# A change to a kernel

A Trainium2 kernel in Tile for eight cores. Each change is traced through the code before it is run; then its result is given, and at the end why.

## The inputs

From the reference program:

~~~python
kernel_name = 'mk_decoder_postln_d1_seqx_r4_000eb5'
~~~

The reference program's inputs, by name, type and shape, before any split over the cores:

~~~text
x: bfloat16 [1, 2048, 256]
ctx_1024: bfloat16 [1, 1601, 256]
L0_attn_Wq: bfloat16 [256, 512]
L0_attn_Wk: bfloat16 [256, 512]
L0_attn_Wv: bfloat16 [256, 512]
L0_attn_Wo: bfloat16 [512, 256]
L0_attn_bo: bfloat16 [256]
L0_xattn_Wq: bfloat16 [256, 256]
L0_xattn_bq: bfloat16 [256]
L0_xattn_Wk: bfloat16 [256, 256]
L0_xattn_bk: bfloat16 [256]
L0_xattn_Wv: bfloat16 [256, 256]
L0_xattn_bv: bfloat16 [256]
L0_xattn_Wo: bfloat16 [256, 256]
L0_xattn_bo: bfloat16 [256]
L0_ffn_gate_w: bfloat16 [16, 256]
L0_ffn_w1: bfloat16 [16, 128, 256]
L0_ffn_w3: bfloat16 [16, 128, 256]
L0_ffn_w2: bfloat16 [16, 256, 128]
L0_ffn_sw1: bfloat16 [128, 256]
L0_ffn_sw3: bfloat16 [128, 256]
L0_ffn_sw2: bfloat16 [256, 128]
~~~

## The kernel

This version passes the check below. Parts that the changes do not touch are left out, as marked.

~~~python
from concourse import bass, mybir
from concourse.masks import make_identity
BF = mybir.dt.bfloat16
F16 = mybir.dt.float16
F32 = mybir.dt.float32
I32 = mybir.dt.int32
ALU = mybir.AluOpType
ACT = mybir.ActivationFunctionType
AX = mybir.AxisListType
ENG = mybir.EngineType
GROUPS = [list(range(8))]
P = 128
NH = 16
HD = 16
NK = 1601
NCH = 13
EPS = 1e-5
SAFE_LO = 1e-25
SAFE_HI = 1e25
def input_shard_spec():
    c = ("core_a", "core_b", "hbm")
    return {
        "x": (None, c, None),
        "L0_ffn_w1": (c, None, None),
        "L0_ffn_w3": (c, None, None),
        "L0_ffn_w2": (c, None, None),
        "L0_attn_Wo": (("core_a", "core_b"), "hbm"),
    }
def kernel(tc, ins, outs):
# ... lines 30 to 40 left out
    ):
        def big(name):
            return ps_s.tile([P, 1024], F32, name=name, tag="s")
        def misc(name, shape=(P, 512), dt=F32):
            return ps_m.tile(list(shape), dt, name=name, tag="m")
        def sb(name, shape, dt):
            return cst.tile(list(shape), dt, name=name)
# ... lines 48 to 67 left out
        def wload(eng, dst, key):
            eng.dma_start(out=dst[:], in_=ins[key].rearrange("(a p) f -> p a f", p=P))
# ... lines 70 to 101 left out
        KVW = 2 * 192 + 2 * NH * 17
# ... lines 103 to 123 left out
        nc.vector.tensor_copy(ident16[:], ident[:])
        identf = sb("identf", [P, P], F32)
        def layernorm_tail(st, rs):
            mv = wk.tile([P, 2], F32, name="mv", tag="mv")
            y = wk.tile([P, 1], F32, name="y", tag="y")
            hv = wk.tile([P, 1], F32, name="hv", tag="hv")
            nc.vector.bn_aggr(mv[rs, :], st[rs, :])
            nc.vector.tensor_scalar(hv[rs, :], mv[rs, 1:2], EPS, None, ALU.add)
            nc.gpsimd.tensor_tensor(y[rs, :], hv[rs, :], mhalf[rs, 0:1], ALU.pow)
            return mv, y
        def layernorm_parts(src, rs):
            st = wk.tile([P, 6], F32, name="st", tag="st")
            nc.vector.bn_stats(st[rs, :], src)
            return layernorm_tail(st, rs)
        man = tc.manual_schedule(engines={ENG.PE, ENG.Activation, ENG.DVE, ENG.SP, ENG.Pool})
        man.__enter__()
        pw = big("pwarm")
        for _ in range(6):
            nc.tensor.matmul(pw[:, 0:512], warm[:, 0:P], warm[:], start=True, stop=True)
        xT = sb("xT", [P, 2, 256], BF)
        pt = misc("pxT", (P, 2, 256), BF)
# ... lines 145 to 150 left out
        vv = sb("vv", [P, 2, 512], F16)
        pk = big("pk")
        pv = big("pv")
        for dst, w in ((pk, wak), (pv, wav)):
            for t in range(2):
# ... lines 156 to 163 left out
        KTL = sb("KTL", [P, 2, 65], F16)
# ... lines 165 to 169 left out
        pcs = [ps_o.tile([P, 260], F32, name="pcA", tag="o"), ps_y.tile([P, 260], F32, name="pcB", tag="y")]
# ... lines 171 to 200 left out
        KVg = cst.tile([P, 8, KVW], F16, name="KVg", tag="KVg")
        KTg = KVg[:, :, 0:384].rearrange("p r (h f) -> p r h f", h=2)
        vg = KVg[:, :, 384:KVW].rearrange("p r (u h e) -> p r u h e", u=2, h=NH)
        eq = cst.tile([P, 2, 512], F32, name="eq", tag="eq")
        qn = sb("qn", [P, 2, 512], F16)
        qT = sb("qT", [P, 4, 256], F16)
        NDEN = 49
        den = sb("den", [P, NDEN], F32)
        sq = den[:, 0:16].rearrange("p (t h) -> p t h", t=2)
        rq = sb("rq", [P, 2, 8], F32)
        pq = big("pq")
        for t in range(2):
            for a in range(2):
# ... lines 214 to 216 left out
        def eqv(t):
            return eq[:, t, :].rearrange("p (h d) -> p h d", h=8)
        def qsum(t):
            nc.vector.tensor_reduce(sq[:, t, :], eqv(t), AX.X, ALU.add)
            nc.vector.reciprocal(rq[:, t, :], sq[:, t, :])
        def qmul(t):
            nc.vector.tensor_tensor(qn[:, t, :].rearrange("p (h d) -> p h d", h=8), eqv(t),
                                    rq[:, t, :].unsqueeze(2).to_broadcast([P, 8, 64]), ALU.mult)
        def qtrans(t):
            pt = misc("pqT", (P, 4, P), F16)
            for j in range(4):
                nc.tensor.transpose(pt[:, j, :], qn[:, t, j * P:(j + 1) * P], ident16[:])
            nc.scalar.copy(qT[:, :, t * P:(t + 1) * P], pt[:])
# ... lines 230 to 246 left out
        rs = sb("rs", [P, 1], F32)
# ... lines 248 to 253 left out
        for h in range(2):
            hs = slice(h * 64, h * 64 + 64)
            nc.tensor.matmul(pG[hs, 0:P], cs[hs, 0:64], wos32[hs, :], start=True, stop=True)
        nc.vector.tensor_scalar(g16[:], pG[:, 0:P], rs[:], 0.125, ALU.mult, ALU.mult)
        Gall = sb("Gall", [P, 8, P], F16)
# ... lines 259 to 273 left out
        KB = sb("KB", [P, 2, 4, P], F16)
        vB = sb("vB", [P, 4, NH, 17], F16)
        def warmup(tile, c, w=512):
            for _ in range(c):
                nc.tensor.matmul(tile[:, 0:w], warm[:, 0:P], warm[:, 0:w], start=True, stop=True)
        pwd = big("pwarm2")
        ptl = misc("ptl", (P, 2, P), BF)
        for a in range(2):
# ... lines 282 to 288 left out
        for t in range(2):
            pa = (ps_o, ps_y)[t].tile([P, 256], F32, name="pa%d" % t, tag="oy"[t])
            nc.tensor.matmul(pa[:], ident[:], xs[:, t, :], start=True, stop=False)
            nc.tensor.matmul(pa[:], ones[0:1, :], bob[0:1, :], start=False, stop=False)
            pas.append(pa)
        qtrans(1)
        x1 = sb("x1", [P, 2, 256], F32)
        x16 = sb("x16", [P, 2, 256], F16)
        x1T = sb("x1T", [P, 2, 2, P], F16)
        QT = sb("QT", [P, 2, 2, P], F16)
        Qm = cst.tile([P, 4, 2, 8, 64], F16, name="Qm", tag="Qm")
        def attn1(t):
            for j in range(4):
                nc.tensor.matmul(pas[t][:], qT[:, j, t * P:(t + 1) * P],
                                 Gall[:, 2 * j:2 * j + 2, :].rearrange("p r f -> p (r f)"), start=False, stop=j == 3)
        def post1c(t):
            pt = misc("px1T", (P, 2, P), F16)
            for a in range(2):
                nc.tensor.transpose(pt[:, a, :], x16[:, t, a * P:(a + 1) * P], ident16[:])
            nc.vector.tensor_copy(x1T[:, t, :, :], pt[:])
        def qproj(t):
            pq = misc("pQT")
            for hf in range(2):
                for a in range(2):
                    nc.tensor.matmul(pq[:, hf * P:(hf + 1) * P], wxq[:, a, hf * P:(hf + 1) * P], x1T[:, t, a, :], start=a == 0, stop=a == 1)
            for hf in range(2):
                nc.vector.tensor_scalar(QT[:, t, hf, :], pq[:, hf * P:(hf + 1) * P], biasf[:, 0, hf:hf + 1], None, ALU.add)
        def qmask(i, eng):
            t, u = divmod(i, 2)
            for hf in range(2):
                eng.tensor_tensor(Qm[:, i, hf, :, :], mask[:], QT[:, t, hf, u * 64:(u + 1) * 64].unsqueeze(1).to_broadcast([P, 8, 64]), ALU.mult)
        def xapply(t, mv, y):
            nc.vector.tensor_scalar(x1[:, t, :], pas[t][:], mv[:, 0:1], y[:], ALU.subtract, ALU.mult)
            nc.gpsimd.tensor_tensor(x1[:, t, :], x1[:, t, :], crb[:], ALU.add)
        attn1(0)
        attn1(1)
# ... lines 325 to 338 left out
        nc.vector.tensor_tensor(crow[:], pr[0:1, 0:256], bxo[:], ALU.add)
        warmup(pwd, 5)
        nc.vector.tensor_scalar(x16[:, 0, :], pas[0][:], mva[:, 0:1], ya[:], ALU.subtract, ALU.mult)
        post1c(0)
# ... lines 343 to 353 left out
        prb = misc("prb")
        nc.tensor.matmul(prb[:, 0:256], ones[0:1, :], crow[:], start=True, stop=True)
        nc.scalar.copy(crb[:], prb[:, 0:256])
        xapply(0, mva, ya)
# ... lines 358 to 368 left out
        def prep_gen():
# ... lines 370 to 382 left out
            yield
            nc.vector.tensor_copy(identf[:], ident[:])
            pt = misc("pg", (P, 2, 16), BF)
            for a in range(2):
# ... lines 387 to 390 left out
            yield
            with tc.collective(replica_groups=GROUPS, shared_outs=[xwall[:]], sems=1) as cc:
                (recv,) = cc.sems
                cc.remote_dma_broadcast_einops(xwall[:], xw[:], remote_sem=recv, repeat="R p f -> S p R f")
                cc.wait_inc(recv, 16, acquire=[xwall[:]])
        ob = sb("ob", [P, 2, 256], F16)
        S2 = den[:, 16:48].rearrange("p (i h) -> p i h", i=4)
        def extract(i, acc):
            t, u = divmod(i, 2)
            us = slice(u * 64, u * 64 + 64)
            rc = S2[:, i, :]
            nc.vector.reciprocal(rc[0:64, :], acc[0:64, :, 16])
            nc.vector.reciprocal(rc[64:128, :], acc[64:128, :, 33])
            obv = ob[:, t, :].rearrange("p (j h d) -> p j h d", h=2, d=HD)
            for h in range(2):
                hs = slice(h * 64, h * 64 + 64)
                nc.vector.tensor_tensor(obv[us, :, h, :], acc[hs, :, 17 * h:17 * h + 16],
                                        rc[hs, :].unsqueeze(2).to_broadcast([64, 8, HD]), ALU.mult)
        yfree = {"free": True}
        uses = []
        def wt(e):
            return wall[:, e // 2, (e % 2) * 768:(e % 2) * 768 + 768] if e < 16 else wsh[:, :]
        def spare(name, shape=(P, 512), dt=F32):
            if yfree["free"]:
                return ps_y.tile(list(shape), dt, name=name, tag="y")
            return misc(name, shape, dt)
        def moe_gen(t, p0, p1, name, sink, ne=2, state=None):
            rs = slice(p0, p1)
            n = p1 - p0
            state = {} if state is None else state
            yield
            pt = spare("poT", (P, 2, n), F16)
            for a in range(2):
                nc.tensor.transpose(pt[:, a, :], ob[rs, t, a * P:(a + 1) * P], ident16[rs, rs])
            obT = wk.tile([P, 2, n], F16, name="obT" + name, tag="obT")
            nc.vector.tensor_copy(obT[:], pt[:])
            yield
            yield
            pa = spare("pa2")
            for a in range(2):
                nc.tensor.matmul(pa[rs, 0:256], obT[:, a, :], wxo[:, a, :], start=a == 0, stop=a == 1)
            r2 = wk.tile([P, 256], F32, name="r2", tag="r" + name)
            nc.vector.tensor_tensor(r2[rs, :], pa[rs, 0:256], x1[rs, t, :], ALU.add)
            mv, y = layernorm_parts(r2[rs, :], rs)
            yield
            yield
            yield
            yield
            x2 = wk.tile([P, 256], F32, name="x2", tag="x2")
            nc.vector.tensor_scalar(x2[rs, :], r2[rs, :], mv[rs, 0:1], y[rs, :], ALU.subtract, ALU.mult)
            yield
            yield
            pt = misc("px2T", (P, 2, n))
            for a in range(2):
                nc.tensor.transpose(pt[:, a, :], x2[rs, a * P:(a + 1) * P], identf[rs, rs])
            x2Tf = wk.tile([P, 2, n], F32, name="x2Tf" + name, tag="x2Tf")
            nc.vector.tensor_copy(x2Tf[:], pt[:])
            x2T = wk.tile([P, 2, n], F16, name="x2T" + name, tag="x2T")
            nc.gpsimd.tensor_copy(x2T[:], x2Tf[:])
            yield
            yield
            pg = misc("pgl")
            for a in range(2):
                nc.tensor.matmul(pg[rs, 0:16], x2Tf[:, a, :], gT[:, a, :], start=a == 0, stop=a == 1)
            lg = wk.tile([P, 16], F32, name="lg", tag="lg")
            nc.vector.tensor_copy(lg[rs, :], pg[rs, 0:16])
            m8 = wk.tile([P, 8], F32, name="m8", tag="m8")
            nc.vector.max(m8[rs, :], lg[rs, :])
            nm = wk.tile([P, 1], F32, name="nm", tag="nm")
            nc.vector.tensor_scalar(nm[rs, :], m8[rs, 0:1], -1.0, None, ALU.mult)
            nc.vector.memset(m8[rs, 4:8], 3.0e38)
            rep = wk.tile([P, 16], F32, name="rep", tag="rep")
            nc.vector.match_replace(rep[rs, :], m8[rs, :], lg[rs, :], -3.0e38)
            groups = [list(range(e, min(e + ne, 17))) for e in range(0, 17, ne)]
            G = len(groups)
            w = ne * n
            hs, ths = {}, {}
            sl = wk.tile([P, 17, n], BF, name="sl", tag="sl")
            Bs = wk.tile([P, 16, n], F16, name="Bs" + name, tag="Bs")
            cw = wk.tile([P, 16], F16, name="cw", tag="cw")
            def hmm(g):
                ph = misc("ph")
                for i, e in enumerate(groups[g]):
                    W = wt(e)
                    for k in range(2):
                        for a in range(2):
                            nc.tensor.matmul(ph[:, k * w + i * n:k * w + (i + 1) * n], W[:, k * 256 + a * P:k * 256 + (a + 1) * P],
                                             x2T[:, a, :], start=a == 0, stop=a == 1)
                hs[g] = ph
            def tanh(g):
                m = len(groups[g]) * n
                ths[g] = wk.tile([P, 256], BF, name="th", tag="th")
                nc.scalar.activation(ths[g][:, 0:m], hs[g][:, 0:m], ACT.Tanh, scale=0.5)
            def flat(tile, g):
                return tile[:, groups[g][0]:groups[g][-1] + 1, :].rearrange("p e q -> p (e q)")
            def act(g):
                m = len(groups[g]) * n
                nc.vector.scalar_tensor_tensor(flat(sl, g), ths[g][:, 0:m], 1.0, hs[g][:, 0:m], ALU.add, ALU.mult)
                nc.vector.tensor_tensor(flat(sl, g), flat(sl, g), hs[g][:, w:w + m], ALU.mult)
            def spread():
                pcw = ps_y.tile([16, n], F16, name="pcw", tag="y")
                nc.tensor.transpose(pcw[:], cw[rs, :], ident16[rs, rs])
                cwT = wk.tile([16, n], F16, name="cwT", tag="cwT")
                nc.vector.tensor_copy(cwT[:], pcw[:])
                uses.append(0)
                dr = nc.dram_tensor("cw_%s%d" % (name, len(uses)), [16, n], F16)
                nc.sync.dma_start(out=dr[:, :], in_=cwT[:])
                nc.sync.dma_start(out=Bs[:].rearrange("p e q -> p (e q)"),
                                  in_=dr[:, :].rearrange("e q -> (e q)").rearrange("(o f) -> o f", o=1).to_broadcast([P, 16 * n]))
            yield
            yield
            hmm(0)
            yield
            for g in range(G):
                if g == 1:
                    el = wk.tile([P, 16], F32, name="el", tag="el")
                    nc.scalar.activation(el[rs, :], lg[rs, :], ACT.Exp, bias=nm[rs, :])
                tanh(g)
                yield
                if g == 1:
                    s4 = wk.tile([P, 1], F32, name="s4", tag="s4")
                    sel = wk.tile([P, 16], F32, name="sel", tag="sel")
                    nc.vector.scalar_tensor_tensor(sel[rs, :], rep[rs, :], -2.9e38, el[rs, :], ALU.is_le, ALU.mult, accum_out=s4[rs, :])
                    nc.vector.reciprocal(s4[rs, :], s4[rs, :])
                    nc.vector.tensor_scalar(cw[rs, :], sel[rs, :], s4[rs, :], None, ALU.mult)
                act(g)
                if g + 1 < G:
                    hmm(g + 1)
                if g == 2:
                    while not yfree["free"]:
                        yield
                        yield
                    spread()
                yield
            yfree["free"] = False
            py = ps_y.tile([P, 256], F32, name="py", tag="y")
            pyT = py[:, 0:2 * n].rearrange("p (a q) -> p a q", a=2)
            quads = [list(range(e, min(e + 4, 17))) for e in range(0, 17, 4)]
            for c in range(len(quads) + 1):
                yield
                if c > 0:
                    for e in quads[c - 1]:
                        for a in range(2):
                            nc.tensor.matmul(pyT[:, a, :], wt(e)[:, 512 + a * P:512 + (a + 1) * P], sl[:, e, :],
                                             start=(e == 0 and a == 0), stop=e == 16, skip_group_check=True)
                if c < 4:
                    v = sl[:, 4 * c:4 * c + 4, :]
                    nc.vector.tensor_tensor(v, v, Bs[:, 4 * c:4 * c + 4, :], ALU.mult)
                yield
            yT = wk.tile([P, 2, n], BF, name="yT" + name, tag="yT")
            nc.scalar.copy(yT[:], pyT)
            yfree["free"] = True
            state["py_free"] = True
            yield
            yield
            pz = spare("pz", (P, 256), BF)
            for a in range(2):
                nc.tensor.transpose(pz[0:n, a * P:(a + 1) * P], yT[:, a, :], ident[:])
            state["pz"] = True
            yield
            r3 = wk.tile([P, 256], F32, name="r3", tag="r" + name)
            nc.vector.tensor_tensor(r3[rs, :], pz[0:n, 0:256], x2[rs, :], ALU.add)
            st = wk.tile([P, 6], F32, name="st3", tag="st")
            nc.vector.bn_stats(st[rs, :], r3[rs, :])
            yield
            mv, y = layernorm_tail(st, rs)
            yield
            yield
            yo = wk.tile([P, 256], BF, name="yo", tag="yo")
            nc.vector.tensor_scalar(yo[rs, :], r3[rs, :], mv[rs, 0:1], y[rs, :], ALU.subtract, ALU.mult)
            sink(t, rs, name, yo)
            yield
        def moe_tail(t, p0, p1, name, sink):
            rs = slice(p0, p1)
            n = p1 - p0
            pt = misc("poT", (P, 2, n), F16)
            for a in range(2):
                nc.tensor.transpose(pt[:, a, :], ob[rs, t, a * P:(a + 1) * P], ident16[rs, rs])
            obT = w1.tile([P, 2, n], F16, name="obT" + name, tag="obT")
            nc.vector.tensor_copy(obT[:], pt[:])
            pa = big("pa2")
            nc.tensor.matmul(pa[rs, 0:256], identf[rs, rs], x1[rs, t, :], start=True, stop=False)
            yield
            for a in range(2):
                nc.tensor.matmul(pa[rs, 0:256], obT[:, a, :], wxo[:, a, :], start=False, stop=a == 1)
            mv, y = layernorm_parts(pa[rs, 0:256], rs)
            yield
            x2 = w1.tile([P, 256], F32, name="x2", tag="x2")
            nc.vector.tensor_scalar(x2[rs, :], pa[rs, 0:256], mv[rs, 0:1], y[rs, :], ALU.subtract, ALU.mult)
            pt = misc("px2T", (P, 2, n))
            for a in range(2):
                nc.tensor.transpose(pt[:, a, :], x2[rs, a * P:(a + 1) * P], identf[rs, rs])
            yield
            x2Tf = w1.tile([P, 2, n], F32, name="x2Tf" + name, tag="x2Tf")
            nc.vector.tensor_copy(x2Tf[:], pt[:])
            x2T = w1.tile([P, 2, n], F16, name="x2T" + name, tag="x2T")
            nc.scalar.copy(x2T[:], pt[:])
            pg = misc("pgl")
            for a in range(2):
                nc.tensor.matmul(pg[rs, 0:16], x2Tf[:, a, :], gT[:, a, :], start=a == 0, stop=a == 1)
            groups = [list(range(8)), [16], list(range(8, 12)), list(range(12, 16))]
            phs = [big("phA"), ps_o.tile([P, 256], F32, name="phS", tag="o"), None, None]
            phs[2] = phs[3] = big("phB")
            off1 = [0, 0, 0, 512]
            off3 = [512, n, 256, 768]
            def hmm(g):
                for i, e in enumerate(groups[g]):
                    W = wt(e)
                    for k, o in enumerate((off1[g], off3[g])):
                        for a in range(2):
                            nc.tensor.matmul(phs[g][:, o + i * n:o + (i + 1) * n], W[:, k * 256 + a * P:k * 256 + (a + 1) * P],
                                             x2T[:, a, :], start=a == 0, stop=a == 1)
            def cols(g):
                return len(groups[g]) * n
            sls = [w1.tile([P, cols(g)], BF, name="slt%d" % g, tag="slt%d" % g) for g in range(4)]
            acs = [w1.tile([P, cols(g)], BF, name="act%d" % g, tag="act%d" % g) for g in range(4)]
            def silu(g):
                nc.scalar.activation(sls[g][:], phs[g][:, off1[g]:off1[g] + cols(g)], ACT.Silu)
            hmm(0)
            yield
            lg = w1.tile([P, 16], F32, name="lg", tag="lg")
            m8 = w1.tile([P, 8], F32, name="m8", tag="m8")
            nm = w1.tile([P, 1], F32, name="nm", tag="nm")
            rep = w1.tile([P, 16], F32, name="rep", tag="rep")
            th = w1.tile([P, 16], F32, name="th", tag="th")
            el = w1.tile([P, 16], F32, name="el", tag="el")
            cw = w1.tile([P, 17], F16, name="cw", tag="cwt")
            s4 = w1.tile([P, 1], F32, name="s4", tag="s4")
            rs4 = w1.tile([P, 1], F32, name="rs4", tag="rs4")
            nc.vector.max(m8[rs, :], pg[rs, 0:16])
            nc.vector.tensor_scalar(nm[rs, :], m8[rs, 0:1], -0.5, None, ALU.mult)
            nc.vector.tensor_copy(lg[rs, :], pg[rs, 0:16])
            nc.vector.memset(m8[rs, 4:8], 3.0e38)
            nc.vector.match_replace(rep[rs, :], m8[rs, :], lg[rs, :], -3.0e38)
            nc.scalar.activation(th[rs, :], lg[rs, :], ACT.Tanh, bias=nm[rs, :], scale=0.5)
            silu(0)
            hmm(1)
            hmm(2)
            silu(1)
            yield
            nc.vector.tensor_scalar(el[rs, :], th[rs, :], -1.0, 1.0, ALU.mult, ALU.add)
            nc.vector.reciprocal(el[rs, :], el[rs, :])
            nc.vector.scalar_tensor_tensor(el[rs, :], th[rs, :], 1.0, el[rs, :], ALU.add, ALU.mult)
            nc.vector.scalar_tensor_tensor(cw[rs, 0:16], rep[rs, :], -2.9e38, el[rs, :], ALU.is_le, ALU.mult, accum_out=s4[rs, :])
            nc.vector.tensor_copy(cw[rs, 16:17], s4[rs, :])
            hmm(3)
            silu(2)
            pbs = [misc("pbA"), misc("pbB")]
            Bs = w1.tile([P, 17, n], F16, name="Bs" + name, tag="Bst")
            for e in list(range(8)) + [16] + list(range(8, 16)):
                dst = pbs[e // 8][:, (e % 8) * n:(e % 8 + 1) * n] if e < 16 else phs[1][:, 128:128 + n]
                nc.tensor.matmul(dst, cw[rs, e:e + 1].to_broadcast([n, P]), ident16[rs, rs], start=True, stop=True)
            nc.scalar.copy(Bs[:, 0:8, :].rearrange("p e q -> p (e q)"), pbs[0][:])
            nc.scalar.copy(Bs[:, 16, :], phs[1][:, 128:128 + n])
            silu(3)
            nc.scalar.copy(Bs[:, 8:16, :].rearrange("p e q -> p (e q)"), pbs[1][:])
            py = ps_y.tile([P, 256], F32, name="py", tag="y")
            def dve(stage, g):
                if stage == 1:
                    nc.vector.tensor_tensor(sls[g][:], sls[g][:], phs[g][:, off3[g]:off3[g] + cols(g)], ALU.mult)
                else:
                    e0 = groups[g][0]
                    nc.vector.tensor_tensor(acs[g][:], sls[g][:], Bs[:, e0:e0 + len(groups[g]), :].rearrange("p e q -> p (e q)"), ALU.mult)
                    for i, e in enumerate(groups[g]):
                        nc.tensor.matmul(py[rs, :], acs[g][:, i * n:(i + 1) * n], wt(e)[:, 512:768], start=e == 0, stop=e == 15)
            for stage, g in ((1, 0), (1, 1), (1, 2), (2, 0), (2, 1), (2, 2), (1, 3)):
                dve(stage, g)
                if (stage, g) == (1, 1):
                    yield
            nc.vector.tensor_scalar(rs4[rs, :], s4[rs, :], 0.5, None, ALU.mult)
            nc.vector.reciprocal(rs4[rs, :], rs4[rs, :])
            dve(2, 3)
            yield
            r3 = w1.tile([P, 256], F32, name="r3", tag="r" + name)
            nc.vector.scalar_tensor_tensor(r3[rs, :], py[rs, :], rs4[rs, :], x2[rs, :], ALU.mult, ALU.add)
            mv, y = layernorm_parts(r3[rs, :], rs)
            yield
            yo = w1.tile([P, 256], BF, name="yo", tag="yo")
            nc.vector.tensor_scalar(yo[rs, :], r3[rs, :], mv[rs, 0:1], y[rs, :], ALU.subtract, ALU.mult)
            sink(t, rs, name, yo)
            yield
        oview = out[0].rearrange("(r p t) c -> p r t c", r=8, t=2)
        yalls = [sb("yall%d" % t, [P, 8, 256], BF) for t in range(2)]
        def gather_out(t, rs, name, yo):
            yall = yalls[t]
            with tc.collective(replica_groups=GROUPS, shared_outs=[yall[rs]], sems=1) as cc:
                (recv,) = cc.sems
                cc.remote_dma_broadcast_einops(yall[rs], yo[rs, :], remote_sem=recv, repeat="R p f -> S p R f")
                cc.wait_inc(recv, 16, acquire=[yall[rs]])
            nc.sync.dma_start(out=oview[rs, :, t, :], in_=yall[rs])
        ORDER = [12] + list(range(12))
        units = [(i, j) for i in range(4) for j in ORDER]
        def kl(j, hf):
            if j < 8:
                return KTg[:, j, hf, 0:P]
            if j < 12:
                return KB[:, hf, j - 8, :]
            return KTL[:, hf, :]
        def vr(j, q):
            v = vg[:, j, 0, 2 * q:2 * q + 2, :] if j < 8 else vB[:, j - 8, 2 * q:2 * q + 2, :] if j < 12 else vL[0:65, 2 * q:2 * q + 2, :]
            return v.rearrange("p h e -> p (h e)")
        pes = {}
        accs = {}
        def score(k):
            i, j = units[k]
            n = P if j < 12 else 65
            ps = big("sc")
            for hf in range(2):
                nc.tensor.matmul(ps[0:n, hf * 512:(hf + 1) * 512], kl(j, hf),
                                 Qm[:, i, hf, :, :].rearrange("p h q -> p (h q)"), start=True, stop=True)
            pe = pp.tile([P, NH, 64], BF, name="pe", tag="pe")
            nc.scalar.activation(pe[0:n].rearrange("p h q -> p (h q)"), ps[0:n, :], ACT.Exp, scale=0.25)
            pes[k] = pe
        def pvmm(k):
            i, j = units[k]
            n = P if j < 12 else 65
            if j == ORDER[0]:
                accs[i] = ps_o.tile([P, 8, 34], F32, name="acc", tag="o")
            for q in range(8):
                nc.tensor.matmul(accs[i][:, q, :], pes[k][0:n, 2 * q:2 * q + 2, :].rearrange("p h q -> p (h q)"),
                                 vr(j, q),
                                 start=(j == ORDER[0] and q == 0), stop=j == ORDER[-1], skip_group_check=True)
        prep = prep_gen()
        bg = []
        def step(gs):
            for g in list(gs):
                try:
                    next(g)
                except StopIteration:
                    if g in bg:
                        bg.remove(g)
        state = {"py_free": False}
        N = len(units)
        score(0)
        score(1)
        for k in range(N):
            step(bg)
            if k + 2 < N:
                score(k + 2)
            pvmm(k)
            i, j = units[k]
            if j == ORDER[-1]:
                extract(i, accs[i])
            if k == N - 1:
                tail = moe_tail(1, 64, 128, "t", gather_out)
                next(tail)
            step(bg)
            step([prep])
            if j == ORDER[-1]:
                if i < 3:
                    bg.append(moe_gen(i // 2, (i % 2) * 64, (i % 2) * 64 + 64, "ab"[i % 2], gather_out, ne=2 if i < 2 else 3, state=state if i == 2 else None))
        dummy = w1.tile([P, 1], F32, name="dummy", tag="dummy")
        nc.scalar.activation(dummy[:], warm[:, 0:1], ACT.Silu)
        def flags():
            nc.vector.tensor_scalar(okg[:], den[:], SAFE_LO, None, ALU.is_ge)
            nc.vector.scalar_tensor_tensor(okg[:], den[:], SAFE_HI, okg[:], ALU.is_le, ALU.mult)
            nc.vector.tensor_reduce(cnt[:], okg[:].unsqueeze(1).to_broadcast([P, 2, NDEN]), AX.X, ALU.add)
            with tc.collective(replica_groups=GROUPS, shared_outs=[cntall[:]], sems=1) as cc:
                (recv,) = cc.sems
                cc.remote_dma_broadcast_einops(cntall[:], cnt[:], remote_sem=recv, repeat="R p f -> S p R f")
                cc.wait_inc(recv, 16, acquire=[cntall[:]])
        def bgs(c):
            for _ in range(2 * c):
                step(bg)
        okg = sb("okg", [P, NDEN], F32)
        cnt = sb("cnt", [P, 2], F32)
        cntall = sb("cntall", [P, 8, 2], F32)
        bad = sb("bad", [1, 1], I32)
        next(tail)
        bgs(3)
        next(tail)
        bgs(1)
        next(tail)
        flags()
        bgs(2)
        next(tail)
        while "pz" not in state:
            step(bg)
        step(bg)
        step(bg)
        next(tail)
        while bg:
            step(bg)
        for _ in tail:
            pass
        pb = misc("pbad")
        nc.tensor.matmul(pb[0:1, 0:16], onesf[:, 0:1], cntall[:].rearrange("p r f -> p (r f)"), start=True, stop=True)
        tot = wk.tile([1, 1], F32, name="tot", tag="tot")
        nc.vector.tensor_reduce(tot[:], pb[0:1, 0:16], AX.X, ALU.add)
        nc.vector.tensor_scalar(bad[:], tot[:], float(2 * 8 * P * NDEN) - 0.5, None, ALU.is_lt)
        vbad = nc.values_load(bad[0:1, 0:1], min_val=0, max_val=1)
        man.__exit__(None, None, None)
        def exact():
            def fb(name, shape, dt=F32):
                return cst.tile(list(shape), dt, name="fb_" + name)
            wxq32, wxo_ = fb("wxq32", [P, 2, 256]), wxo
            nc.vector.tensor_copy(wxq32[:], wxq[:])
            maskc = fb("maskc", [P, 8])
            nc.vector.tensor_copy(maskc[:], mask[:, :, 0])
            xTa = cst.tile([P, 2, 16, P], BF, name="fb_xTa", tag="Qm")
            for i in range(16):
                r, t = divmod(i, 2)
                pt = misc("fxT", (P, 2, P), BF)
                for a in range(2):
                    nc.tensor.transpose(pt[:, a, :], xwall[:, r, t * 256 + a * P:t * 256 + (a + 1) * P], ident[:])
                nc.vector.tensor_copy(xTa[:, :, i, :], pt[:])
            K32 = fb("K32", [P, 2, NCH, P])
            V32 = cst.tile([P, NCH, 256], F32, name="fb_V32", tag="KVg")
            for j in range(NCH):
                n = P if j < 12 else 65
                cf = wk.tile([P, 256], BF, name="fcf", tag="yo")
                if n < P:
                    nc.vector.memset(cf[:], 0.0)
                nc.sync.dma_start(out=cf[0:n, :], in_=cin[j * P:j * P + n, :])
                pt = misc("fcT", (P, 2, P), BF)
                for a in range(2):
                    nc.tensor.transpose(pt[:, a, :], cf[:, a * P:(a + 1) * P], ident[:])
                cfT = wk.tile([P, 2, P], BF, name="fcfT", tag="th")
                nc.vector.tensor_copy(cfT[:], pt[:])
                pk = misc("fK")
                for hf in range(2):
                    for a in range(2):
                        nc.tensor.matmul(pk[:, hf * P:(hf + 1) * P], wxk[:, a, hf * P:(hf + 1) * P], cfT[:, a, :], start=a == 0, stop=a == 1)
                for hf in range(2):
                    nc.vector.tensor_scalar(K32[:, hf, j, :], pk[:, hf * P:(hf + 1) * P], biasf[:, 1, hf:hf + 1], None, ALU.add)
                pv = misc("fV")
                for a in range(2):
                    nc.tensor.matmul(pv[:, 0:256], cfT[:, a, :], wxv[:, a, :], start=a == 0, stop=a == 1)
                nc.vector.tensor_copy(V32[:, j, :], pv[:, 0:256])
            G32 = cst.tile([P, 4, 256], F32, name="fb_G32", tag="eq")
            kT = fb("kT", [P, 2048])
            c32 = fb("c32", [P, P])
            wo32 = fb("wo32", [P, 256])
            kst = fb("kst", [P, 4])
            xTf = xTa[:].rearrange("p a i q -> p a (i q)")
            for j in range(4):
                js = slice(j * P, (j + 1) * P)
                for g in range(4):
                    pk = misc("fk")
                    for a in range(2):
                        nc.tensor.matmul(pk[:], wak[:, a, js], xTf[:, a, g * 512:(g + 1) * 512], start=a == 0, stop=a == 1)
                    nc.vector.tensor_copy(kT[:, g * 512:(g + 1) * 512], pk[:])
                nc.vector.tensor_reduce(kst[:, 0:1], kT[:], AX.X, ALU.max)
                nc.vector.tensor_scalar(kst[:, 1:2], kst[:, 0:1], -1.0, None, ALU.mult)
                nc.scalar.activation(kT[:], kT[:], ACT.Exp, bias=kst[:, 1:2])
                nc.vector.tensor_reduce(kst[:, 2:3], kT[:], AX.X, ALU.add)
                nc.vector.reciprocal(kst[:, 3:4], kst[:, 2:3])
                pcx = ps_o.tile([P, P], F32, name="fpc", tag="o")
                for i in range(16):
                    pe = misc("fe")
                    nc.tensor.transpose(pe[:, 0:P], kT[:, i * P:(i + 1) * P], identf[:])
                    for a in range(2):
                        nc.tensor.matmul(pe[:, P:2 * P], xTa[:, a, i, :], wav[:, a, js], start=a == 0, stop=a == 1)
                    ev = wk.tile([P, 2 * P], F32, name="fev", tag="r")
                    nc.vector.tensor_copy(ev[:], pe[:, 0:2 * P])
                    nc.tensor.matmul(pcx[:], ev[:, P:2 * P], ev[:, 0:P], start=i == 0, stop=i == 15)
                nc.vector.tensor_copy(c32[:], pcx[:])
                nc.vector.tensor_copy(wo32[:].rearrange("p (w f) -> p w f", w=2), xwall[:, 2 * j:2 * j + 2, 512:640])
                pg = misc("fg")
                for h in range(2):
                    hs = slice(h * 64, h * 64 + 64)
                    nc.tensor.matmul(pg[hs, 0:256], c32[hs, hs], wo32[hs, :], start=True, stop=True)
                nc.vector.tensor_scalar(G32[:, j, :], pg[:, 0:256], kst[:, 3:4], 0.125, ALU.mult, ALU.mult)
            xbf = fb("xbf", [P, 256], BF)
            x32 = fb("x32", [P, 256])
            xTi = fb("xTi", [P, 2, P], BF)
            q32 = fb("q32", [P, 8, 64])
            qst = fb("qst", [P, 3, 8])
            qT32 = fb("qT32", [P, 4, P])
            x1f = fb("x1f", [P, 256])
            x1T32 = fb("x1T32", [P, 2, P])
            QT32 = fb("QT32", [P, 2, P])
            Qh = fb("Qh", [P, P])
            pf = kT[:, 0:NCH * P]
            hst = fb("hst", [P, 8])
            K32f = K32[:].rearrange("p h j q -> p h (j q)")
            ALLR = slice(0, P)
            with tc.For_i(0, 8, 1) as r:
                for t in range(2):
                    nc.vector.tensor_copy(xbf[:], xwall[:, bass.ds(r, 1), t * 256:(t + 1) * 256].rearrange("p o c -> p (o c)"))
                    nc.vector.tensor_tensor(x32[:], xbf[:], bob[:], ALU.add)
                    pt = misc("fxi", (P, 2, P), BF)
                    for a in range(2):
                        nc.tensor.transpose(pt[:, a, :], xbf[:, a * P:(a + 1) * P], ident[:])
                    nc.vector.tensor_copy(xTi[:], pt[:])
                    pq = misc("fq")
                    for a in range(2):
                        nc.tensor.matmul(pq[:], xTi[:, a, :], waq[:, a, :], start=a == 0, stop=a == 1)
                    pqv = pq[:].rearrange("p (h d) -> p h d", h=8)
                    nc.vector.tensor_reduce(qst[:, 0, :], pqv, AX.X, ALU.max)
                    nc.vector.tensor_tensor(q32[:], pqv, qst[:, 0, :].unsqueeze(2).to_broadcast([P, 8, 64]), ALU.subtract)
                    nc.scalar.activation(q32[:], q32[:], ACT.Exp)
                    nc.vector.tensor_reduce(qst[:, 1, :], q32[:], AX.X, ALU.add)
                    nc.vector.reciprocal(qst[:, 2, :], qst[:, 1, :])
                    nc.vector.tensor_tensor(q32[:], q32[:], qst[:, 2, :].unsqueeze(2).to_broadcast([P, 8, 64]), ALU.mult)
                    pt = misc("fqT", (P, 4, P))
                    for j in range(4):
                        nc.tensor.transpose(pt[:, j, :], q32[:, 2 * j:2 * j + 2, :].rearrange("p h d -> p (h d)"), identf[:])
                    nc.vector.tensor_copy(qT32[:], pt[:])
                    pa = misc("fa")
                    for j in range(4):
                        nc.tensor.matmul(pa[:, 0:256], qT32[:, j, :], G32[:, j, :], start=j == 0, stop=j == 3)
                    r1 = wk.tile([P, 256], F32, name="fr1", tag="r")
                    nc.vector.tensor_tensor(r1[:], pa[:, 0:256], x32[:], ALU.add)
                    mv, y = layernorm_parts(r1[:], ALLR)
                    nc.vector.tensor_scalar(x1f[:], r1[:], mv[:, 0:1], y[:], ALU.subtract, ALU.mult)
                    nc.vector.tensor_tensor(x1[:, t, :], x1f[:], crb[:], ALU.add)
                    pt = misc("fx1", (P, 2, P))
                    for a in range(2):
                        nc.tensor.transpose(pt[:, a, :], x1f[:, a * P:(a + 1) * P], identf[:])
                    nc.vector.tensor_copy(x1T32[:], pt[:])
                    pq = misc("fQ", (P, 2, P))
                    for hf in range(2):
                        for a in range(2):
                            nc.tensor.matmul(pq[:, hf, :], wxq32[:, a, hf * P:(hf + 1) * P], x1T32[:, a, :], start=a == 0, stop=a == 1)
                    for hf in range(2):
                        nc.vector.tensor_scalar(QT32[:, hf, :], pq[:, hf, :], biasf[:, 0, hf:hf + 1], None, ALU.add)
                    for h in range(NH):
                        hf = h // 8
                        nc.vector.tensor_scalar(Qh[:], QT32[:, hf, :], maskc[:, h % 8:h % 8 + 1], None, ALU.mult)
                        s0, s1 = big("fs0"), big("fs1")
                        for c in range(2):
                            nc.tensor.matmul(s0[:, c * 512:(c + 1) * 512], Qh[:], K32f[:, hf, c * 512:(c + 1) * 512], start=True, stop=True)
                        nc.tensor.matmul(s1[:, 0:512], Qh[:], K32f[:, hf, 1024:1536], start=True, stop=True)
                        nc.tensor.matmul(s1[:, 512:577], Qh[:], K32f[:, hf, 1536:1601], start=True, stop=True)
                        nc.vector.tensor_reduce(hst[:, 0:1], s0[:], AX.X, ALU.max)
                        nc.vector.tensor_reduce(hst[:, 1:2], s1[:, 0:577], AX.X, ALU.max)
                        nc.vector.tensor_tensor(hst[:, 2:3], hst[:, 0:1], hst[:, 1:2], ALU.max)
                        nc.vector.tensor_scalar(hst[:, 3:4], hst[:, 2:3], -0.25, None, ALU.mult)
                        nc.scalar.activation(pf[:, 0:1024], s0[:], ACT.Exp, bias=hst[:, 3:4], scale=0.25)
                        nc.scalar.activation(pf[:, 1024:1601], s1[:, 0:577], ACT.Exp, bias=hst[:, 3:4], scale=0.25)
                        nc.vector.tensor_reduce(hst[:, 4:5], pf[:, 0:1601], AX.X, ALU.add)
                        nc.vector.reciprocal(hst[:, 5:6], hst[:, 4:5])
                        po = ps_o.tile([P, HD], F32, name="fpo", tag="o")
                        for g in range(4):
                            w = 4 if g < 3 else 1
                            n = P if g < 3 else 65
                            pt = misc("fp", (P, 4, P))
                            for c in range(w):
                                j = 4 * g + c
                                nc.tensor.transpose(pt[0:n, c, :], pf[:, j * P:j * P + n], identf[:])
                            pT = wk.tile([P, 4, P], F32, name="fpT", tag="fpT")
                            nc.vector.tensor_copy(pT[0:n, 0:w, :], pt[0:n, 0:w, :])
                            for c in range(w):
                                j = 4 * g + c
                                nc.tensor.matmul(po[:], pT[0:n, c, :], V32[0:n, j, h * HD:(h + 1) * HD], start=j == 0, stop=j == NCH - 1)
                        nc.vector.tensor_scalar(ob[:, t, h * HD:(h + 1) * HD], po[:], hst[:, 5:6], None, ALU.mult)
                    def store(t, rs, name, yo):
                        nc.sync.dma_start(out=oview[rs, bass.ds(r, 1), t, :].rearrange("p o c -> p (o c)"), in_=yo[rs, :])
                    for u in range(2):
                        for _ in moe_gen(t, u * 64, u * 64 + 64, "ab"[u], store):
                            pass
        with tc.If(vbad == 1, preferred_fallthrough_block=False):
            exact()
~~~

## The check

Each version is built for the chip and then run in the instruction-level simulator with its race detector on. The run must end, and the outputs must be finite and agree with the reference within bounds. A version can fail by a data race, a semaphore race, a deadlock, NaN or inf, wrong values, a read of memory that it has not written, or a refusal by the build. The simulator fills memory that was never written with NaN and refuses most reads of bytes that still belong to an earlier tile. Tile gives a tile its slot at its first write; tiles of one tag take their slots in the order in which the code first writes them, while other ready work may be reordered; a deadlock over slots is found when the kernel is built.

## Change 1, to the kernel above

~~~diff
--- before.py
+++ after.py
@@ -563,17 +563,20 @@
         def moe_tail(t, p0, p1, name, sink):
             rs = slice(p0, p1)
             n = p1 - p0
+            pa = big("pa2")
+            nc.tensor.matmul(pa[rs, 0:256], identf[rs, rs], x1[rs, t, :], start=True, stop=False)
+            warmup(pa[:, 512:1024], 1)
+            yield
             pt = misc("poT", (P, 2, n), F16)
             for a in range(2):
                 nc.tensor.transpose(pt[:, a, :], ob[rs, t, a * P:(a + 1) * P], ident16[rs, rs])
             obT = w1.tile([P, 2, n], F16, name="obT" + name, tag="obT")
             nc.vector.tensor_copy(obT[:], pt[:])
-            pa = big("pa2")
-            nc.tensor.matmul(pa[rs, 0:256], identf[rs, rs], x1[rs, t, :], start=True, stop=False)
             yield
             for a in range(2):
                 nc.tensor.matmul(pa[rs, 0:256], obT[:, a, :], wxo[:, a, :], start=False, stop=a == 1)
             mv, y = layernorm_parts(pa[rs, 0:256], rs)
+            warmup(pa[:, 512:1024], 5)
             yield
             x2 = w1.tile([P, 256], F32, name="x2", tag="x2")
             nc.vector.tensor_scalar(x2[rs, :], pa[rs, 0:256], mv[rs, 0:1], y[rs, :], ALU.subtract, ALU.mult)
@@ -625,23 +628,23 @@
             nc.scalar.activation(th[rs, :], lg[rs, :], ACT.Tanh, bias=nm[rs, :], scale=0.5)
             silu(0)
             hmm(1)
-            hmm(2)
-            silu(1)
-            yield
             nc.vector.tensor_scalar(el[rs, :], th[rs, :], -1.0, 1.0, ALU.mult, ALU.add)
             nc.vector.reciprocal(el[rs, :], el[rs, :])
             nc.vector.scalar_tensor_tensor(el[rs, :], th[rs, :], 1.0, el[rs, :], ALU.add, ALU.mult)
             nc.vector.scalar_tensor_tensor(cw[rs, 0:16], rep[rs, :], -2.9e38, el[rs, :], ALU.is_le, ALU.mult, accum_out=s4[rs, :])
             nc.vector.tensor_copy(cw[rs, 16:17], s4[rs, :])
-            hmm(3)
-            silu(2)
+            yield
+            silu(1)
             pbs = [misc("pbA"), misc("pbB")]
             Bs = w1.tile([P, 17, n], F16, name="Bs" + name, tag="Bst")
             for e in list(range(8)) + [16] + list(range(8, 16)):
                 dst = pbs[e // 8][:, (e % 8) * n:(e % 8 + 1) * n] if e < 16 else phs[1][:, 128:128 + n]
                 nc.tensor.matmul(dst, cw[rs, e:e + 1].to_broadcast([n, P]), ident16[rs, rs], start=True, stop=True)
+            hmm(2)
+            hmm(3)
             nc.scalar.copy(Bs[:, 0:8, :].rearrange("p e q -> p (e q)"), pbs[0][:])
             nc.scalar.copy(Bs[:, 16, :], phs[1][:, 128:128 + n])
+            silu(2)
             silu(3)
             nc.scalar.copy(Bs[:, 8:16, :].rearrange("p e q -> p (e q)"), pbs[1][:])
             py = ps_y.tile([P, 256], F32, name="py", tag="y")
@@ -729,10 +732,12 @@
                 score(k + 2)
             pvmm(k)
             i, j = units[k]
+            if k == N - 1:
+                tail = moe_tail(1, 64, 128, "t", gather_out)
+                next(tail)
             if j == ORDER[-1]:
                 extract(i, accs[i])
             if k == N - 1:
-                tail = moe_tail(1, 64, 128, "t", gather_out)
                 next(tail)
             step(bg)
             step([prep])
@@ -761,14 +766,13 @@
         next(tail)
         bgs(1)
         next(tail)
+        next(tail)
+        while not state["py_free"]:
+            step(bg)
         flags()
-        bgs(2)
         next(tail)
         while "pz" not in state:
             step(bg)
-        step(bg)
-        step(bg)
-        next(tail)
         while bg:
             step(bg)
         for _ in tail:
~~~

### Trace

1. The diff, in order.
 - Tail head: `pa` (tag "s", two banks), its identity matmul and `warmup(pa[:, 512:1024], 1)` come first, followed by an added yield. The `poT`/`obT` work comes after it.
 - Five warmups follow the layernorm.
 - Tail middle: the `cw` chain moves before its yield. `silu(1)`, the broadcast matmuls into `pbA`, `pbB` (tag "m") and `phs[1]` follow, then `hmm(2)`, `hmm(3)` into `phB`, with `silu(2)` later on ScalarE.
 - Main loop, k = 51: the first `next(tail)` precedes `extract`; the second follows it.
 - End: one `next(tail)` added and a later one removed, a loop on `py_free`, `flags()` moved later, `bgs(2)` and two steps removed.

2. Yields of the new tail: Y1 pa, Y2 obT, Y3 statistics, Y4 px2T, Y5 hmm(0), Y6 cw, Y7 after `dve(1,1)`, Y8 after `dve(2,3)`, Y9 after the statistics of `r3`, Y10 sink. Calls: Y1, extract, Y2 in the loop; Y3, bgs(3), Y4, bgs(1), Y5, Y6, py_free loop, flags, Y7; then the background drains and `for _ in tail` runs Y8, Y9 and Y10. No piece is skipped, and `ob` for i = 3 is written by `extract` before Y2 reads it.

3. Does a warmup disturb the open sum in `pa`? Each row is 4096 bytes: columns 0:256 lie in the first 2 KiB bank, 512:1024 fill the second. The Trainium skill's PSUM page says a starting matmul clears bits only in the bank holding its output. The sum in bank 0 with `start=False` therefore still adds to the x1 term. `warm` serves 512 columns already, and slicing the passed view by `[:, 0:512]` stays inside it. The five later warmups write bank 1 while VectorE reads bank 0, so no bank is shared.

4. Can the earlier `pa` be stuck for a slot? Scores 50 and 51 were written at k = 48 and 49; their only readers are Exp activations, already issued, and `pvmm` consumes `pe`. Even with two "s" slots, pa, phA and phB follow in that order: phB needs the release of pa, whose final reader is the x2 subtraction between Y3 and Y4. That precedes `hmm(2)` in Y6→Y7. The pool depth is not printed, but two slots suffice.

5. Do the "m" tiles cross with background unit c? px2T is held across bgs(1), as `ph` may hold one other slot; each `act(g)` reads its `ph` before `hmm(g+1)` writes another. `pgl` is read by the max and copy between Y5 and Y6, with no background step between. `pbA` and `pbB` are written after `py_free`. From there c takes only `pz`, and `yfree["free"]` is True by then, so it uses tag "y". No demand for "m" remains until pbA and pbB have had their copies issued; `pbad` comes later.

6. Tag "y": `py` of the tail is now named before `pz`. Its first write is in `dve(2,0)`, after Y7. `pz` is written and read into `r3` while bg drains, before that. Slots follow first writes: c's py, pz, tail's py. A cycle does not form.

7. Middle reorder. `cw` needs `th`, activated before `silu(0)`; `s4` is written before column 16. Broadcast e = 16 writes phs[1] columns 128:192, beside hmm(1)'s 0:128 in one bank; `silu(1)` is issued first, and `dve(1,1)` reads 64:128 later. Tile orders same-bank accesses of this tile. hmm(2) fills phB 0:512, hmm(3) 512:1024; silu(2) and silu(3) come after both. PE waits on silu(1), which waits only on hmm(1): closed. The ACT copies wait on earlier PE work only.

8. Does the `py_free` loop end? Unit c receives `state`, sets the key after its yT copy, and remains in bg until then; the earlier units release `yfree`. Up to bgs(1), the count of background steps matches the old code.

9. `flags()` runs after `extract(3)`, so all den columns used are covered, and `okg`, `cnt`, `cntall` are created above it. The collective order is code order on every core; c's and the tail's gathers still follow. `cntall` is read only by pbad.

10. `identf` comes from partly unseen `prep_gen`; the printed copy and one step per unit place it well before k = 51. mv and y of the tail live across bgs(3), the same span of steps as before.

11. Forecast: a pass. The riskiest new access is the tail's `py` after `pz` on tag "y"; `while bg: step(bg)` before `for _ in tail` puts pz's last reader ahead of it.

Verdict before the run: it passes the check (chance of passing: 86 in 100).

### Result

The version passed the check.

## Why change 1 passed

A near version deadlocked:

~~~text
concourse.bass_interp.DeadlockException: Deadlock detected!
Tile poT_1795 (needed by I-1796, InstMatmult from kernel.py::573) is waiting for a slot of tag 'm' of pool 'ps_m' (bufs=2); all of that tag's slots are held by pdum_1789, ph_1761.
If the tiles on a line above must be live at the same time, raise bufs= for their tag or give some of them another tag.
Core 0, ins I-1797, InstMatmult from kernel.py::573 deadlocked waiting for instruction I-1796, InstMatmult from kernel.py::573 to start in instruction I-1797
Core 0, ins I-1799, InstTensorCopy from kernel.py::575 deadlocked waiting for instruction I-1797, InstMatmult from kernel.py::573 to complete in instruction I-1799
[cut]
~~~

From that version to this one:

~~~diff
--- before.py
+++ after.py
@@ -566,6 +566,5 @@
             pa = big("pa2")
             nc.tensor.matmul(pa[rs, 0:256], identf[rs, rs], x1[rs, t, :], start=True, stop=False)
-            pd = misc("pdum")
-            warmup(pd, 1)
+            warmup(pa[:, 512:1024], 1)
             yield
             pt = misc("poT", (P, 2, n), F16)
@@ -578,5 +577,5 @@
                 nc.tensor.matmul(pa[rs, 0:256], obT[:, a, :], wxo[:, a, :], start=False, stop=a == 1)
             mv, y = layernorm_parts(pa[rs, 0:256], rs)
-            warmup(pd, 5)
+            warmup(pa[:, 512:1024], 5)
             yield
             x2 = w1.tile([P, 256], F32, name="x2", tag="x2")
~~~

The change could most easily have broken on the two slots of tag "m". Its warmups need somewhere to write, and this version uses `warmup(pa[:, 512:1024], 1)` and later `warmup(pa[:, 512:1024], 5)`. They use the spare second bank of the "s" tile that the tail already holds.

The near version used `pd = misc("pdum")` instead. That tile took an "m" slot at its first warmup and kept it until `warmup(pd, 5)`, which stands after `poT`'s transposes in PE code order. The other slot was held by a `ph` of the background unit, whose remaining `act(g)` reads come only with a later `step(bg)`, likely queued on VectorE behind the `obT` copy. `poT` needs a slot between those points, so neither holder could be released. The message says this: `bufs=2`, both slots held by `pdum_1789` and `ph_1761`, with `poT_1795` waiting.

Here `poT` takes the slot beside `ph`, and `nc.vector.tensor_copy(obT[:], pt[:])` frees it. The bank-0 sum survives because the PSUM page gives a starting matmul a zero region of its own bank only. The slot rule comes from the message and the code. The near version failed with a `DeadlockException` that names slots of a Tile tag, so it yields no program for a chip.

The trace in hindsight. The forecast was right. Step 3 cleared the new warmup target, and step 5 counted the "m" tiles: `px2T` beside one `ph`, `pgl` with no background step between, and `pbA`/`pbB` after the `py_free` loop. Step 5 did not count `poT` beside `ph`, the very demand that deadlocked in the near version; two slots cover that pair. Step 4 allowed for an unprinted "s" depth, and step 10 leaned on the partly unseen `prep_gen`. The pass settles, for the simulator, the slot order of "y" in step 6, the middle reorder in step 7, and the `identf` doubt.

To carry over. When filler matmuls are added to a coroutine whose PSUM tag is shared with other coroutines, list every tile of that tag live from the filler's first write to its last, and compare the count with `bufs`. If a spare bank of an already held tile serves instead, check that it is not the bank of an open accumulation.
